# A change to a kernel

A Trainium2 kernel in Tile. Each change is traced through the code before it is run; then its result is given, and at the end why.

## The inputs

From the reference program:

~~~python
kernel_name = 'mk_gnn_ffn_d2_gnn_r16_0528b3'
~~~

The reference program's inputs, by name, type and shape:

~~~text
x: float32 [3125, 256]
src: int32 [50000]
dst: int32 [50000]
edge_type_16: int32 [50000]
edge_weight1: float32 [50000, 1]
L0_gnn_weight: float32 [16, 256, 256]
L0_ffn_gate_w: float32 [256, 16]
L0_ffn_gate_b: float32 [16]
L0_ffn_w1: float32 [16, 256, 512]
L0_ffn_w2: float32 [16, 256, 512]
L0_ffn_w3: float32 [16, 512, 256]
L1_gnn_W1: float32 [256, 256]
L1_gnn_a_src1: float32 [8, 32]
L1_gnn_a_dst1: float32 [8, 32]
L1_gnn_b1: float32 [256]
L1_gnn_W2: float32 [256, 256]
L1_gnn_a_src2: float32 [8, 32]
L1_gnn_a_dst2: float32 [8, 32]
L1_gnn_b2: float32 [256]
L1_ffn_sW1: float32 [256, 256]
L1_ffn_sb1: float32 [256]
L1_ffn_sW2: float32 [256, 128]
L1_ffn_sb2: float32 [128]
L1_ffn_sW3: float32 [128, 256]
L1_ffn_sb3: float32 [256]
L1_ffn_eW1: float32 [4, 256, 128]
L1_ffn_eb1: float32 [4, 128]
L1_ffn_eW2: float32 [4, 128, 64]
L1_ffn_eb2: float32 [4, 64]
L1_ffn_eW3: float32 [4, 64, 256]
L1_ffn_eb3: float32 [4, 256]
L1_ffn_gW: float32 [256, 4]
L1_ffn_gb: float32 [4]
~~~

## The kernel

This version passes the check below. Parts that the changes do not touch are left out, as marked.

~~~python
from contextlib import ExitStack
import concourse.bass as bass
import concourse.tile as tile
from concourse import mybir
from concourse._compat import with_exitstack
F32 = mybir.dt.float32
BF16 = mybir.dt.bfloat16
I32 = mybir.dt.int32
AF = mybir.ActivationFunctionType
OP = mybir.AluOpType
AX = mybir.AxisListType
PSUM = bass.MemoryType.PSUM
DRAM = bass.MemoryType.DRAM
N = 3125
T = 25
R = 125
D = 256
E = 50000
J = E // R
RELS = 16
H = 8
HD = 32
CT = 17
CE = CT * 128
NC = 416
NG = 4
CG = NC // NG
# ... lines 28 to 33 stand in the diff
EPS = 1e-5
@with_exitstack
def gnn_kernel(ctx: ExitStack, tc: tile.TileContext, a: dict, out: bass.AP):
    nc = tc.nc
    const = ctx.enter_context(tc.tile_pool(name="const", bufs=1))
    res = ctx.enter_context(tc.tile_pool(name="res", bufs=1))
    dram = ctx.enter_context(tc.tile_pool(name="dram", bufs=1, space=DRAM))
    iota_i = const.tile([128, 128], I32, name="iota_i")
    nc.gpsimd.iota(iota_i, pattern=[[1, 128]], base=0, channel_multiplier=-1)
    ident = const.tile([128, 128], F32, name="ident")
    nc.vector.tensor_scalar(ident, iota_i, 0.0, None, op0=OP.is_equal)
    before = const.tile([128, 128], F32, name="before")
    nc.vector.tensor_scalar(before, iota_i, 0.0, None, op0=OP.is_gt)
    iota_r = const.tile([128, 128], F32, name="iota_r")
    nc.gpsimd.iota(iota_r, pattern=[[1, 128]], base=0, channel_multiplier=0,
                   allow_small_or_imprecise_dtypes=True)
    iota_p = const.tile([128, 1], F32, name="iota_p")
    nc.gpsimd.iota(iota_p, pattern=[[0, 1]], base=0, channel_multiplier=1,
                   allow_small_or_imprecise_dtypes=True)
    ones = const.tile([128, 128], F32, name="ones")
    nc.vector.memset(ones, 1.0)
    x_nodes = a["x"].rearrange("(t d) f -> d t f", d=R)
    out_nodes = out.rearrange("(t d) f -> d t f", d=R)
    xr = res.tile([R, T, D], F32, name="xr")
# ... lines 58 to 66 stand in the diff
            nc.scalar.copy(xT[:, k, t0 * R:(t0 + nt) * R], p[:, :nt * R])
# ... lines 68 to 74 stand in the diff
            xc = pool.tile([R, 4, D], F32, name="ln_xc", bufs=2) if xn is None else xn[:, t0:t0 + nt, :]
            sq = pool.tile([R, D], F32, name="ln_sq", bufs=2)
            nc.vector.tensor_reduce(st[:, :nt, 0:1], x, AX.X, OP.add)
            nc.vector.tensor_scalar(st[:, :nt, 1:2], st[:, :nt, 0:1], 1.0 / D, None, op0=OP.mult)
            nc.vector.tensor_sub(xc[:, :nt, :], x, st[:, :nt, 1:2].to_broadcast([R, nt, D]))
            for t in range(nt):
                nc.scalar.activation(sq, xc[:, t, :], AF.Square, accum_out=st[:, t, 2:3])
            nc.vector.tensor_scalar(st[:, :nt, 2:3], st[:, :nt, 2:3], 1.0 / D, EPS, op0=OP.mult, op1=OP.add)
            nc.scalar.activation(st[:, :nt, 3:4], st[:, :nt, 2:3], AF.Sqrt)
# ... lines 84 to 90 stand in the diff
            out=dst, out_offset=None, in_=table,
            in_offset=bass.IndirectOffsetOnAxis(ap=idx, axis=0))
    def after_all(load, scatters):
        for s in scatters:
            tc.add_manual_dep(load.ins, s.name,
                              mybir.DependencyInfo(mybir.DependencyClass.Sync, mybir.DependencyReason.DATA),
                              reason="all rows")
    def top2(pool, p, n, rev):
        hot, val = [], []
# ... lines 100 to 135 left out
    def blank_slots(pool, used, after=None):
        xs = dram.tile([used * SL, D], F32, name=f"xs{used}")
        zero = pool.tile([128, D], F32, name=f"zero{used}")
# ... lines 139 to 152 left out
            xn = pool.tile([R, T, D], F32, name="xn")
            with ExitStack() as sub:
                sb = sub.enter_context(tc.tile_pool(name="route", bufs=1))
                ps_ln = sub.enter_context(tc.tile_pool(name="ps_ln", bufs=1, space=PSUM))
                xT = sb.tile([128, 2, N], F32, name="xT")
# ... lines 158 to 176 left out
                go = sb.tile([128, n_e, T], F32, name="go")
# ... lines 178 to 198 left out
                base = sb.tile([R, T, n_e], F32, name="base")
# ... lines 200 to 229 left out
                xc = pool.tile([128, nj, D], F32, name="xc", bufs=3)
# ... lines 231 to 249 left out
                p = psum.tile([128, nj, D], F32, name="py", bufs=2)
# ... lines 251 to 290 left out
            xT = pool.tile([128, 2, N], F32, name="xT")
# ... lines 292 to 344 left out
    def in_general(ctx):
        keep = ctx.enter_context(tc.tile_pool(name="keep", bufs=1))
        src_i = keep.tile([128, NC], I32, name="src_i")
        rg_i = keep.tile([128, NC], I32, name="rg_i")
# ... lines 349 to 352 left out
        lo_rows = dram.tile([NC, 128], F32, name="lo_rows")
# ... lines 354 to 405 left out
                run = pool.tile([R, VB, J], F32, name="run", bufs=2)
# ... lines 407 to 411 left out
                part = pool.tile([R, J], F32, name="part", bufs=2)
# ... lines 413 to 421 left out
            lo = pool.tile([R, J], F32, name="lo", bufs=2)
# ... lines 423 to 429 left out
            e_int = srt.tile([R, 3, J], I32, name="e_int")
            for k, name in enumerate(("src", "edge_type_16", "dst")):
                nc.sync.dma_start(e_int[:, k, :], a[name].rearrange("(p j) -> p j", p=R))
            e_w = srt.tile([R, J], F32, name="e_w")
# ... lines 434 to 440 left out
            table = dram.tile([N * RELS, D], F32, name="table")
            ps_t = st.enter_context(tc.tile_pool(name="ps_t", bufs=2, space=PSUM))
            xT = xTp.tile([128, 2, N], F32, name="xT")
# ... lines 444 to 454 left out
            rec = srt.tile([R, J, 4], F32, name="rec", tag="edges")
# ... lines 456 to 485 left out
                    tr = wk.tile([R, RELS // 2 * D], F32, name="tr", bufs=2)
# ... lines 487 to 509 left out
            dst_f = keep.tile([128, NC], F32, name="dst_f")
# ... lines 511 to 516 left out
                oh = wk.tile([128, R], F32, name="oh", bufs=4)
# ... lines 518 to 528 left out
        carry = keep2.tile([H, 4, NC], F32, name="carry")
# ... lines 530 to 535 left out
                p = ps_t.tile([128, NG, 128], F32, name="ptr", bufs=2)
# ... lines 537 to 558 left out
                p = ps_t.tile([H, NC], F32, name="ptr", bufs=2)
# ... lines 560 to 572 left out
        with tc.tile_pool(name="blank", bufs=1) as pool:
            xs = blank_slots(pool, NS)
        experts(xs)
        def attention(pool, xT, w_name, s_name, d_name, l, finish):
# ... lines 577 to 584 left out
                wx = sb.tile([128, 2, D + 2 * H], F32, name="wx")
                nc.sync.dma_start(wx[:, :, :D], a[w_name].rearrange("(k p) o -> p k o", p=128))
                av = sb.tile([128, 2, 2], F32, name="av")
# ... lines 588 to 649 left out
                        rows = sb.tile([R, CB, 128], F32, name="rows", bufs=2)
# ... lines 651 to 669 left out
                        p = ps.tile([128, 4, 128], F32, name="pm")
# ... lines 671 to 677 left out
                    p = ps.tile([H, NC], F32, name="pm")
                    for g in range(NG):
                        nc.tensor.transpose(p[:, g * CG:(g + 1) * CG], v[:, g, :, q], ident[:CG, :CG])
                    run = sb.tile([H, NC], F32, name="run", bufs=2)
# ... lines 682 to 691 left out
                    p = ps.tile([128, NG, H], F32, name="pm")
# ... lines 693 to 704 left out
                        p = ps.tile([128, 4, CG], F32, name="pm")
# ... lines 706 to 713 left out
            with ExitStack() as sub:
                sb = sub.enter_context(tc.tile_pool(name=f"sum{l}", bufs=1))
                ps = sub.enter_context(tc.tile_pool(name=f"ps_sum{l}", bufs=3, space=PSUM))
# ... lines 717 to 726 left out
                    oh = sb.tile([128, R], F32, name="oh", bufs=4)
# ... lines 728 to 743 left out
        with ExitStack() as st:
# ... lines 745 to 751 left out
            xT = pool.tile([128, 2, N], F32, name="xT")
            with tc.tile_pool(name="ln3", bufs=1) as ln, tc.tile_pool(name="ps_ln3", bufs=1, space=PSUM) as ps:
                layernorm_T(ln, ps, xT)
            def elu(sb, acc):
                with tc.tile_pool(name="ps_elu", bufs=1, space=PSUM) as ps:
# ... lines 757 to 772 left out
    def by_tiles(ctx, start_i, hard):
        keep = ctx.enter_context(tc.tile_pool(name="keep_t", bufs=1))
        PARTS = ((0, 6), (6, 12), (12, CT))
        src_i = keep.tile([128, T, CT], I32, name="src_t")
        lo = keep.tile([128, T, CT], F32, name="lo_t")
        step = keep.tile([128, T, CT + 1], BF16, name="step")
        lo_rows = dram.tile([T, CT, 128], BF16, name="lo_rows_t")
        flip_i = keep.tile([128, 128], I32, name="flip_i")
        nc.gpsimd.iota(flip_i, pattern=[[1, 128]], base=-127, channel_multiplier=1)
        flip = keep.tile([128, 128], F32, name="flip")
# ... lines 783 to 795 stand in the diff
            nc.vector.tensor_sub(rest[:, 0], src, dst[:, 0, :])
# ... lines 797 to 806 stand in the diff
                    nc.sync.dma_start(w_rel[:, k, r0:r0 + 8], a["L0_gnn_weight"]
                                      [r0:r0 + 8, k * 128:(k + 1) * 128, :].rearrange("r p o -> p r o"))
                if r0 == 0:
                    load_x(1, 5)
# ... lines 811 to 821 stand in the diff
                             (e_int[0], a["src"].rearrange("(p j) -> p j", p=R)),
# ... lines 823 to 838 stand in the diff
                nc.vector.memset(start, float(E))
                nc.vector.tensor_copy(start[:, :T], p[0:1, :])
                nc.vector.tensor_copy(hard[:, T:T + 1], start[:, 0:1])
                nc.vector.memset(start[:, 0:1], 0.0)
                nc.vector.tensor_copy(start_i, start[:, :T])
                nc.vector.tensor_sub(hard[:, :T], start[:, 1:], start[:, :T])
                nc.vector.tensor_scalar(hard[:, :T], hard[:, :T], float(CE), None, op0=OP.is_gt)
                rec = sb.tile([R, J, 4], F32, name="rec_t")
                nc.vector.tensor_copy(rec[:, :, 3], dst_f[:, 1:])
                for k in range(2):
                    nc.vector.tensor_copy(rec[:, :, k], e_int[k])
                nc.vector.tensor_copy(rec[:, :, 2], e_w)
                blank = sb.tile([128, CT, 4], F32, name="blank_t")
                nc.gpsimd.memset(blank, 0.0)
                nc.gpsimd.memset(blank[:, :, 3:4], -1.0)
                nc.gpsimd.dma_start(recs[E:, :].rearrange("(q c) k -> q (c k)", q=128),
# ... lines 855 to 874 stand in the diff
                nc.vector.tensor_scalar(step[:, :, 1:CT], step[:, :, 1:CT], NEG, None, op0=OP.mult)
                p = ps.tile([T, 2, 128], F32, name="p_tr", bufs=3)
                for k, i in ((0, 0), (1, CT - 1)):
                    nc.tensor.transpose(p[:, k, :], lo[:, :, i], ident)
# ... lines 879 to 885 left out
                cm = sb.tile([T, 4, 128], BF16, name="cm")
                for k, j, o in ((0, joins[:, :128], cm), (1, joins[:, 1:], cm[:, :, ::-1])):
                    on = sb.tile([T, 128], F32, name="on", bufs=2)
# ... lines 889 to 895 stand in the diff
                    p = ps.tile([107, 128], F32, name="p_tr", bufs=3)
# ... lines 897 to 909 stand in the diff
                    off = sb.tile([128, H], F32, name="off", bufs=2)
                    nc.vector.tensor_scalar(off, iota_r[:, :H], -float(HD), iota_p, op0=OP.mult, op1=OP.add)
# ... lines 912 to 918 left out
                for k in range(2):
# ... lines 920 to 925 left out
                    for m in range(2):
                        nc.tensor.matmul(p, wT[:, m, :], ab[:, m].rearrange("p k h -> p (k h)"),
# ... lines 928 to 936 stand in the diff
                    p = ps.tile([R, 2 * D], F32, name="p_tr", bufs=3)
                    for k in range(2):
                        m = nc.tensor.matmul(p, xT[:, k, t * R:(t + 1) * R],
                                             w_rel[:, k, r0:r0 + 2, :].rearrange("p r o -> p (r o)"),
                                             start=(k == 0), stop=(k == 1))
                    nc.scalar.copy(tr[:, 2 * q * D:(2 * q + 2) * D], p)
# ... lines 943 to 954 stand in the diff
                    for half in range(2):
                        tr = tb.tile([R, RELS // 2 * D], F32, name="tr", bufs=2)
                        m = half_of_table(t, half, tr)
# ... lines 958 to 964 stand in the diff
                                i = 9 + 4 * (t // 3)
# ... lines 966 to 979 stand in the diff
            pool = st.enter_context(tc.tile_pool(name="moe_t", bufs=1))
# ... lines 981 to 996 stand in the diff
                                  zero[:, None, :].to_broadcast([128, (c1 - c0) * SL // 128, D]))
# ... lines 998 to 1001 left out
            nc.sync.dma_start(gb, bass.AP(tensor=a["L0_ffn_gate_b"].tensor, offset=a["L0_ffn_gate_b"].offset,
# ... lines 1003 to 1010 stand in the diff
                b.k, b.t0, b.n, b.used, b.xs = k, t0, n, USED[k], xs[k]
                b.ys = dram.tile([b.used * SL, D], F32, name=f"ys{k}")
                b.tot, b.mean, b.sq, b.rstd = (pool.tile([R, n], F32, name=f"ln2_{i}{k}") for i in range(4))
                batches.append(b)
# ... lines 1015 to 1056 stand in the diff
                nc.vector.tensor_scalar(w.b.mean[:, i:i + 1], w.b.tot[:, i:i + 1], -1.0 / D, None, op0=OP.mult)
                w.xn = pool.tile([R, D], F32, name="xn", bufs=T - TA)
                nc.scalar.activation(w.xn, x, AF.Identity, bias=w.b.mean[:, i:i + 1])
# ... lines 1060 to 1066 left out
            def turn(w, p):
                turned = p[:, 256:256 + 2 * R].rearrange("p (k r) -> p k r", k=2)
                for k in range(2):
                    nc.tensor.transpose(turned[:, k, :], w.xn[:, k * 128:(k + 1) * 128], ident[:R, :R])
                w.xT = pool.tile([128, 2, R], F32, name="xT", bufs=2)
                nc.scalar.copy(w.xT, turned)
# ... lines 1073 to 1077 left out
            def routing(b):
# ... lines 1079 to 1097 left out
                for k in range(2):
# ... lines 1099 to 1109 left out
                    val.append(v)
                    if k == 0:
                        q = small("top_rest", n_e)
# ... lines 1113 to 1119 stand in the diff
                                 both.rearrange("p t e -> p (t e)"), start=True, stop=True)
                nc.tensor.matmul(p_tot.rearrange("p t e -> p (t e)"), ones[:R, :],
# ... lines 1122 to 1134 left out
                go = by_expert("go")
# ... lines 1136 to 1208 left out
                u.xc = pool.tile([128, nj, D], F32, name="xc", bufs=3)
# ... lines 1210 to 1231 left out
                    u.py = ps.tile([128, nj, D], F32, name="py")
# ... lines 1233 to 1269 left out
            def fetch_back(w):
                w.y = []
                for k in range(2):
                    y = pool.tile([R, D], F32, name="y", bufs=6)
                    in_turn(gather(y, w.b.ys, w.b.pos[k][:, w.i:w.i + 1]))
                    w.y.append(y)
            def add_back(w):
                for k in range(2):
# ... lines 1278 to 1284 stand in the diff
                nc.scalar.mul(h, p[:R, :D + 2 * H], w.b.rstd[:, w.i:w.i + 1])
                nc.sync.dma_start(tabs[0][w.t * R:(w.t + 1) * R, :], h[:, :DX])
                in_parts(pool, ad1[:, w.t], h[:, DX:])
            def back_beside(b):
# ... lines 1289 to 1291 left out
                for w in b.items:
# ... lines 1293 to 1298 left out
                    yield
                factors(b, 0, b.n)
# ... lines 1301 to 1307 stand in the diff
                        yield
            def back_alone(b):
                for w in b.items[:3]:
                    fetch_back(w)
                for k in range(b.n + 2):
                    if k + 3 < b.n:
                        fetch_back(b.items[k + 3])
                    if k < b.n:
                        add_back(b.items[k])
# ... lines 1317 to 1323 stand in the diff
                for _ in range(n):
                    try:
                        next(steps)
                    except StopIteration:
                        return False
                return True
# ... lines 1330 to 1367 stand in the diff
                while take(route, 1):
                    take(slot_steps, 1)
# ... lines 1370 to 1377 left out
        with ExitStack() as st:
            pool = st.enter_context(tc.tile_pool(name="gat_t", bufs=1))
            ps = st.enter_context(tc.tile_pool(name="ps_gat_t", bufs=2, space=PSUM))
            fixed = st.enter_context(tc.tile_pool(name="fixed_g", bufs=1, space=PSUM))
            fx = fixed.tile([128, 128 + D], F32, name="fx")
            iota_ps, bias_ps = fx[:, :R], fx[:R, 128:]
# ... lines 1384 to 1400 left out
            def fetch(w):
                w.g = []
                for k, (i0, i1) in enumerate(PARTS):
                    g = pool.tile([128, i1 - i0, DX], F32, name=f"g{k}", bufs=2)
                    for i in range(i0, i1):
                        gather(g[:, i - i0, :], w.h_tab, src_i[:, w.t, i:i + 1])
                    w.g.append(g)
            def fetch_rows(w):
                w.rows = pool.tile([R, CT * 128], BF16, name="rows", bufs=2)
                nc.sync.dma_start(w.rows, bass.AP(tensor=lo_rows.tensor, offset=lo_rows.offset + w.t * CE,
                                                  ap=[[0, R], [1, CE]]))
                w.cm = pool.tile([H, 4, 128], BF16, name="cm", bufs=3)
# ... lines 1413 to 1432 left out
                w.oh = pool.tile([128, CT, R], F32, name="oh", bufs=2)
# ... lines 1434 to 1436 left out
                run = pool.tile([H, 2, 128], F32, name="run", bufs=2)
# ... lines 1438 to 1476 left out
            def summed(w, k):
                if k == 0:
                    w.p = ps.tile([R, DX], F32, name="p_sum")
                i0, i1 = PARTS[k]
                for i in range(i0, i1):
                    nc.tensor.matmul(w.p, w.oh[:, i, :], w.m[k][:, i - i0, :], start=(i == 0), stop=(i == CT - 1))
# ... lines 1483 to 1569 left out
                xT = pool.tile([128, 2, R], F32, name="xT", bufs=3)
# ... lines 1571 to 1749 left out
            def run(s, *steps):
# ... lines 1751 to 1755 left out
            def end(s):
                run(s, (6, finish), (4, shared_out), (0, normalize), (1, gates), (2, choice), (3, shares))
            with tc.manual_schedule():
# ... lines 1759 to 1772 stand in the diff
            in_general(st)
_INS = [
    "x", "src", "dst", "edge_type_16", "edge_weight1", "L0_gnn_weight", "L0_ffn_gate_w", "L0_ffn_gate_b",
# ... lines 1776 to 1795 left out
~~~

## The check

Each version is built for the chip and then run in the instruction-level simulator with its race detector on. The run must end, and the outputs must be finite and agree with the reference within bounds. A version can fail by a data race, a semaphore race, a deadlock, NaN or inf, wrong values, a read of memory that it has not written, or a refusal by the build. The simulator fills memory that was never written with NaN and refuses most reads of bytes that still belong to an earlier tile. Tile gives a tile its slot at its first write; tiles of one tag take their slots in the order in which the code first writes them, while other ready work may be reordered; a deadlock over slots is found when the kernel is built. The race detector takes semaphore waits and drains, with what follows from them, as order. Queue order serves between TensorE's matmuls and transposes, except in the row-tile case below; on another engine it does not order a compute instruction's write after an earlier compute instruction's read, whatever the distance. It also counts as data races, when nothing orders them, two engines on one PSUM bank and 32-partition quadrant, reads included; two matmuls from different row tiles of one tiling mode into one bank and quadrant; and two Pool instructions in which different Q7 cores both read or both write the same 16 partitions, the cores being counted from each operand's start partition. A wait on an engine's compute instruction covers its earlier compute instructions. Most reads of SBUF or PSUM bytes last written under another tensor's name are refused, padding included.

## Change 1, to the kernel above

~~~diff
--- before.py
+++ after.py
@@ -28,6 +28,9 @@
 VB = 5
 SL = 256
 NS = (2 * N - RELS) // SL + RELS
+SA = 11
+CA, CB = 8, 10
+CP = CA + CB
 TA = 11
 USED = (19, 22)
 NEG = -1.0e38
@@ -58,9 +61,9 @@
     def load_x(t0, t1):
         nc.sync.dma_start(xr[:, t0:t1, :], x_nodes[:, t0:t1, :])
     load_x(0, 1)
-    def transpose_nodes(src, xT, psum, t0, nt):
+    def transpose_nodes(src, xT, psum, t0, nt, bufs=2):
         for k in range(2):
-            p = psum.tile([128, 4 * R], F32, name="ptr", bufs=2)
+            p = psum.tile([128, 4 * R], F32, name="ptr", bufs=bufs)
             for t in range(nt):
                 nc.tensor.transpose(p[:, t * R:(t + 1) * R], src[:, t, k * 128:(k + 1) * 128],
                                     ident[:R, :R])
@@ -68,7 +71,7 @@
     def layernorm_T(*args):
         for _ in layernorm_groups(*args):
             pass
-    def layernorm_groups(pool, psum, xT, xn=None):
+    def layernorm_groups(pool, psum, xT, xn=None, bufs=2):
         for t0, nt in [(0, 1)] + [(t, 4) for t in range(1, T, 4)]:
             x = xr[:, t0:t0 + nt, :]
             st = pool.tile([R, 4, 4], F32, name="ln_st", bufs=2)
@@ -84,7 +87,7 @@
             nc.vector.reciprocal(st[:, :nt, 3:4], st[:, :nt, 3:4])
             nc.vector.tensor_mul(xc[:, :nt, :], xc[:, :nt, :], st[:, :nt, 3:4].to_broadcast([R, nt, D]))
             yield
-            transpose_nodes(xc, xT, psum, t0, nt)
+            transpose_nodes(xc, xT, psum, t0, nt, bufs)
             yield
     def gather(dst, table, idx):
         return nc.gpsimd.indirect_dma_start(
@@ -783,13 +786,30 @@
         nc.vector.tensor_scalar(flip, flip_i, 0.0, None, op0=OP.is_equal)
         carry = dram.tile([T, 4, 128], BF16, name="carry_t")
         recs = dram.tile([E + CE, 4], F32, name="recs")
-        table = dram.tile([N * RELS, D], F32, name="table_t")
+        tables = [dram.tile([n * R * RELS, D], F32, name=f"table_t{k}") for k, n in enumerate((SA, T - SA))]
         DX = D + H
         ad1 = keep.tile([R, T, 3, H], BF16, name="ad1")
         wk_st = ctx.enter_context(ExitStack())
         wk = wk_st.enter_context(tc.tile_pool(name="wk_t", bufs=1))
-        rg_i = wk.tile([128, T, CT], I32, name="rg_t")
-        w_e = wk.tile([128, T, CT], F32, name="w_t")
+        wk_ps = wk_st.enter_context(tc.tile_pool(name="ps_wk_t", bufs=1, space=PSUM))
+        rg_i = wk.tile([128, T, CP], I32, name="rg_t")
+        lo_p = wk.tile([128, T, CP], F32, name="lo_p")
+        w_p = wk.tile([128, T, CP], F32, name="w_p")
+        zero = wk.tile([128, D], F32, name="zero")
+        nc.gpsimd.memset(zero, 0.0)
+        iota_b = wk.tile([128, 128], BF16, name="iota_b")
+        nc.vector.tensor_copy(iota_b, iota_r)
+        held = wk_ps.tile([128, 512], F32, name="held")
+        nc.vector.tensor_copy(held[:, :64], iota_b.bitcast(F32))
+        lanes_ps = held[:, :64].bitcast(BF16)
+        iota_ps = lanes_ps[:, :R]
+        W0 = 64 + T * CA
+        def held_weights(h, t0, t1):
+            if h == 0:
+                return held[:, 64 + t0 * CA:64 + t1 * CA].rearrange("q (t i) -> q t i", i=CA)
+            if t0 == T - 1:
+                return held[:, 64:64 + CB].rearrange("q (t i) -> q t i", i=CB)
+            return held[:, W0 + t0 * CB:W0 + t1 * CB].rearrange("q (t i) -> q t i", i=CB)
         def in_parts(pool, dst, src):
             rest = pool.tile([R, 2, H], F32, name="rest", bufs=2)
             nc.vector.tensor_copy(dst[:, 0, :], src)
@@ -797,10 +817,67 @@
             nc.vector.tensor_copy(dst[:, 1, :], rest[:, 0])
             nc.vector.tensor_sub(rest[:, 1], rest[:, 0], dst[:, 1, :])
             nc.vector.tensor_copy(dst[:, 2, :], rest[:, 1])
+        class Item:
+            pass
+        rels = []
+        for h in range(2):
+            for t in range(T):
+                r = Item()
+                r.n, r.h, r.t = len(rels), h, t
+                r.parts = ((0, 4), (4, 8)) if h == 0 else ((8, 13), (13, 18))
+                rels.append(r)
+        sums_of = []
+        def in_turn(g):
+            tc.stamp_issue_order_token(g.ins, "rows")
+            return g
+        def fetch(r, k, stamp=False):
+            if k == 0:
+                r.g, r.rows = [], []
+            i0, i1 = r.parts[k]
+            g = wk.tile([128, 5, D], F32, name="g", bufs=6)
+            rows = [gather(g[:, i - i0, :], tables[r.h], rg_i[:, r.t, i:i + 1]) for i in range(i0, i1)]
+            if stamp:
+                for x in rows:
+                    in_turn(x)
+            n = 2 * r.n + k
+            if n >= 6:
+                after_all(rows[0], [sums_of[n - 6]])
+            r.g.append(g)
+            r.rows.append([x.ins for x in rows])
+        def hot(r, k):
+            i0, i1 = r.parts[k]
+            if k == 0:
+                r.oh = []
+            full = [128, i1 - i0, R]
+            oh = wk.tile([128, 5, R], F32, name="oh", bufs=4)
+            o = oh[:, :i1 - i0]
+            c0 = CA * r.h
+            nc.vector.tensor_tensor(o, lo_p[:, r.t, i0:i1, None].to_broadcast(full),
+                                    iota_ps[:, None, :].to_broadcast(full), OP.is_equal)
+            nc.vector.tensor_mul(o, o, held_weights(r.h, r.t, r.t + 1)[:, 0, i0 - c0:i1 - c0, None].to_broadcast(full))
+            r.oh.append(oh)
+        def summed(r, k):
+            if k == 0:
+                r.p = wk_ps.tile([128, 512], F32, name="sum", bufs=2)
+            i0, i1 = r.parts[k]
+            for i in range(i0, i1):
+                m = nc.tensor.matmul(r.p[:R, :D], r.oh[k][:, i - i0, :], r.g[k][:, i - i0, :],
+                                     start=(i == r.parts[0][0]), stop=(i == r.parts[1][1] - 1))
+                if i == i0:
+                    after_all(m, r.rows[k])
+            sums_of.append(m.ins)
+        def half_summed(r):
+            for k in range(2):
+                summed(r, k)
+                fetch(rels[r.n + 2], k)
+                hot(rels[r.n + 1], k)
+            summed_up(r)
+        def summed_up(r):
+            nc.vector.tensor_add(xr[:, r.t, :], xr[:, r.t, :], r.p[:R, :D])
         with ExitStack() as mk:
-            ps = mk.enter_context(tc.tile_pool(name="ps_t", bufs=2, space=PSUM))
+            ps = mk.enter_context(tc.tile_pool(name="ps_t", bufs=1, space=PSUM))
+            tb = mk.enter_context(tc.tile_pool(name="tb_t", bufs=1))
             sb = mk.enter_context(tc.tile_pool(name="mk_t", bufs=1))
-            tb = mk.enter_context(tc.tile_pool(name="tb_t", bufs=1))
             w_rel = tb.tile([128, 2, RELS, D], F32, name="w_rel_t")
             for r0 in range(0, RELS, 8):
                 for k in range(2):
@@ -811,11 +888,11 @@
             load_x(5, 9)
             xT = tb.tile([128, 2, N], F32, name="xT_t")
             ln = mk.enter_context(tc.tile_pool(name="ln1_t", bufs=1))
-            dst_i = sb.tile([R, J], I32, name="dst_i")
-            last_i = sb.tile([R, 1], I32, name="last_i")
-            e_int = [sb.tile([R, J], I32, name=f"e_int{k}_t") for k in range(2)]
-            e_w = sb.tile([R, J], F32, name="e_w_t")
-            def load_edges(after):
+            def load_edges(sb, after):
+                dst_i = sb.tile([R, J], I32, name="dst_i")
+                last_i = sb.tile([R, 1], I32, name="last_i")
+                e_int = [sb.tile([R, J], I32, name=f"e_int{k}_t") for k in range(2)]
+                e_w = sb.tile([R, J], F32, name="e_w_t")
                 nc.vector.memset(last_i, -1)
                 for d, x in ((dst_i, a["dst"].rearrange("(p j) -> p j", p=R)),
                              (last_i[1:R, :], a["dst"].rearrange("(p j) -> p j", p=R)[:R - 1, J - 1:J]),
@@ -823,16 +900,19 @@
                              (e_int[1], a["edge_type_16"].rearrange("(p j) -> p j", p=R)),
                              (e_w, a["edge_weight1"].rearrange("(p j) o -> p (j o)", p=R))):
                     after_all(nc.gpsimd.dma_start(d, x), [after])
-            def edge_records():
+                return dst_i, last_i, e_int, e_w
+            def edge_records(sb, dst_i, last_i, e_int, e_w):
                 dst_f = sb.tile([R, J + 1], F32, name="dst_f")
                 nc.vector.tensor_copy(dst_f[:, 1:], dst_i)
                 nc.vector.tensor_copy(dst_f[:, 0:1], last_i)
-                m = sb.tile([R, T, J], BF16, name="m_lie")
-                for t in range(1, T):
-                    nc.vector.tensor_scalar(m[:, t, :], dst_f[:, 1:], float(R * t), None, op0=OP.is_lt)
-                nc.vector.tensor_tensor(m[:, 0, :], dst_f[:, 1:], dst_f[:, :J], OP.is_lt)
                 counts = sb.tile([R, T], F32, name="counts_lie")
-                nc.vector.tensor_reduce(counts, m, AX.X, OP.add)
+                for t0 in range(0, T, 5):
+                    m = sb.tile([R, 5, J], BF16, name="m_lie", bufs=2)
+                    for t in range(max(t0, 1), t0 + 5):
+                        nc.vector.tensor_scalar(m[:, t - t0, :], dst_f[:, 1:], float(R * t), None, op0=OP.is_lt)
+                    if t0 == 0:
+                        nc.vector.tensor_tensor(m[:, 0, :], dst_f[:, 1:], dst_f[:, :J], OP.is_lt)
+                    nc.vector.tensor_reduce(counts[:, t0:t0 + 5], m, AX.X, OP.add)
                 p = ps.tile([R, T], F32, name="p_tr", bufs=3)
                 nc.tensor.matmul(p, ones[:R, :R], counts, start=True, stop=True)
                 start = sb.tile([1, T + 1], F32, name="start")
@@ -855,20 +935,104 @@
                                     blank.rearrange("q c k -> q (c k)"))
                 nc.gpsimd.dma_start(recs[:E, :].rearrange("(p j) k -> p (j k)", p=R),
                                     rec.rearrange("p j k -> p (j k)"))
-            def edges_of_tiles():
-                rt = sb.tile([128, T, CT, 4], F32, name="rt")
+            def tile_edges(name, dt=F32, w=(), sb=sb):
+                return sb.tile([128, T, CT, *w], dt, name=name)
+            def edges_of_tiles(sp):
+                rt, row0 = tile_edges("rt", w=(4,), sb=sp), tile_edges("row0", sb=sp)
+                nc.gpsimd.iota(row0, pattern=[[R, T], [0, CT]], base=0, channel_multiplier=0,
+                               allow_small_or_imprecise_dtypes=True)
                 for t in range(T):
                     e0 = nc.gpsimd.value_load(start_i[0:1, t:t + 1], min_val=0, max_val=E)
                     nc.gpsimd.dma_start(rt[:, t].rearrange("q i k -> q (i k)"),
                                       recs[bass.ds(e0, CE), :].rearrange("(q i) k -> q (i k)", q=128))
+                return rt, row0
+            def places(sp, rt, row0):
+                nc.vector.tensor_sub(lo, rt[:, :, :, 3], row0)
+                own = tile_edges("own", sb=sp)
+                nc.vector.tensor_scalar(own, lo, 0.0, None, op0=OP.is_ge)
+                nc.vector.scalar_tensor_tensor(own, lo, float(R), own, op0=OP.is_lt, op1=OP.mult)
+                of = [tile_edges(f"of{h}", sb=sp) for h in range(2)]
+                nc.vector.scalar_tensor_tensor(of[0], rt[:, :, :, 0], float(SA * R), own, op0=OP.is_lt, op1=OP.mult)
+                nc.vector.tensor_sub(of[1], own, of[0])
+                go = tile_edges("go_t", sb=sp)
+                nc.vector.memset(go, 1.0)
+                nc.vector.memset(go[:, :, 0:1], 0.0)
+                run = [tile_edges(f"run{h}_t", sb=sp) for h in range(2)]
+                p = ps.tile([128, 512], F32, name="pm")
+                for h in range(2):
+                    nc.vector.tensor_tensor_scan(*(v.rearrange("q t i -> q (t i)") for v in (run[h], go, of[h])),
+                                                 0.0, OP.mult, OP.add)
+                    last = sp.tile([128, T], F32, name="last_t", bufs=2)
+                    nc.vector.tensor_copy(last, run[h][:, :, CT - 1])
+                    nc.tensor.matmul(p[:, h * T:(h + 1) * T], before, last, start=True, stop=True)
+                    nc.tensor.matmul(p[:, (2 + h) * T:(3 + h) * T], ones, last, start=True, stop=True)
+                yield
+                for h, (c0, c) in enumerate(((0, CA), (CA, CB))):
+                    nc.vector.tensor_tensor(run[h], run[h], p[:, h * T:(h + 1) * T, None].to_broadcast([128, T, CT]),
+                                            OP.add)
+                    nc.vector.tensor_scalar(hard[:, T + 3 + h * T:T + 3 + (h + 1) * T],
+                                            p[0:1, (2 + h) * T:(3 + h) * T], 128.0 * c, None, op0=OP.is_gt)
+                    nc.vector.scalar_tensor_tensor(of[h], run[h], 128.0 * c, of[h], op0=OP.is_le, op1=OP.mult)
+                    nc.vector.scalar_tensor_tensor(run[h], run[h], 128.0 * c0, of[h], op0=OP.add, op1=OP.mult)
+                place = tile_edges("place", I32, sb=sp)
+                nc.vector.scalar_tensor_tensor(place, run[0], -1.0, run[1], op0=OP.add, op1=OP.add)
+                part = tile_edges("part_i", I32, sb=sp)
+                for dst, n, op in ((lane, 127, OP.bitwise_and), (chunk, 7, OP.arith_shift_right)):
+                    nc.vector.tensor_scalar(part, place, n, None, op0=op)
+                    nc.vector.tensor_copy(dst, part)
+                yield
+                nc.vector.scalar_tensor_tensor(own, rt[:, :, :, 0], float(RELS), rt[:, :, :, 1],
+                                               op0=OP.mult, op1=OP.add)
+                nc.vector.scalar_tensor_tensor(place, of[1], -float(SA * R * RELS), own, op0=OP.mult, op1=OP.add)
+                for k, (n, op) in enumerate(((8, OP.arith_shift_right), (255, OP.bitwise_and))):
+                    nc.vector.tensor_scalar(part, place, n, None, op0=op)
+                    nc.vector.tensor_copy(along[:, :, :, k], part)
+                nc.vector.tensor_copy(along[:, :, :, 2], lo)
+                nc.vector.tensor_copy(along[:, :, :, 3], rt[:, :, :, 2])
+                nc.vector.tensor_sub(go, rt[:, :, :, 2], along[:, :, :, 3])
+                nc.vector.tensor_copy(along[:, :, :, 4], go)
+                nc.vector.tensor_sub(go, go, along[:, :, :, 4])
+                nc.vector.tensor_copy(along[:, :, :, 5], go)
                 nc.vector.tensor_copy(src_i, rt[:, :, :, 0])
-                nc.vector.scalar_tensor_tensor(rg_i, rt[:, :, :, 0], float(RELS), rt[:, :, :, 1],
-                                               op0=OP.mult, op1=OP.add)
-                nc.vector.tensor_copy(w_e, rt[:, :, :, 2])
-                row0 = sb.tile([128, T, CT], F32, name="row0")
-                nc.gpsimd.iota(row0, pattern=[[R, T], [0, CT]], base=0, channel_multiplier=0,
-                               allow_small_or_imprecise_dtypes=True)
-                nc.vector.tensor_sub(lo, rt[:, :, :, 3], row0)
+                yield
+            def sent(sp):
+                made = []
+                for t in range(T + 2):
+                    if t > 1 and (t % 4 == 1 or t == T + 1):
+                        t1 = t - 1
+                        t0 = (t1 - 1) // 4 * 4
+                        v = p[:, :(t1 - t0) * CP * 6].rearrange("q (c f) -> q c f", f=6)
+                        def of_tiles(x):
+                            return x[:, t0:t1].rearrange("q t c -> q (t c)")
+                        low = sp.tile([128, 4 * CP], F32, name="low")[:, :(t1 - t0) * CP]
+                        nc.vector.tensor_copy(low, v[:, :, 1])
+                        nc.vector.scalar_tensor_tensor(of_tiles(rg_i), v[:, :, 0], 256.0, low,
+                                                       op0=OP.mult, op1=OP.add)
+                        nc.vector.tensor_copy(of_tiles(lo_p), v[:, :, 2])
+                        nc.vector.tensor_reduce(of_tiles(w_p), v[:, :, 3:], AX.X, OP.add)
+                        nc.vector.tensor_copy(held_weights(0, t0, t1), w_p[:, t0:t1, :CA])
+                        if t0 < T - 1:
+                            nc.vector.tensor_copy(held_weights(1, t0, t1), w_p[:, t0:t1, CA:])
+                    if t < T:
+                        to = sp.tile([128, CT, 128], BF16, name="to_lane", bufs=2)
+                        nc.vector.tensor_tensor(to, lane[:, t, :, None].to_broadcast([128, CT, 128]),
+                                                lanes_ps[:, None, :].to_broadcast([128, CT, 128]), OP.is_equal)
+                        at = sp.tile([128, CT, CP], BF16, name="at_chunk", bufs=2)
+                        nc.vector.tensor_tensor(at, chunk[:, t, :, None].to_broadcast([128, CT, CP]),
+                                                lanes_ps[:, None, :CP].to_broadcast([128, CT, CP]), OP.is_equal)
+                        rec = sp.tile([128, CT, CP, 6], BF16, name="rec_p", bufs=2)
+                        nc.vector.tensor_mul(rec, at[:, :, :, None].to_broadcast([128, CT, CP, 6]),
+                                             along[:, t, :, None, :].to_broadcast([128, CT, CP, 6]))
+                        made.append((to, rec))
+                    if 0 < t <= T:
+                        if t % 4 == 1:
+                            p = ps.tile([128, 512], F32, name="pm")
+                        to, rec = made[t - 1]
+                        c = (t - 1) % 4 * CP * 6
+                        for i in range(CT):
+                            nc.tensor.matmul(p[:, c:c + CP * 6], to[:, i, :], rec[:, i].rearrange("q c f -> q (c f)"),
+                                             start=(i == 0), stop=(i == CT - 1))
+                    yield
             def edge_changes():
                 nc.vector.memset(step, NEG)
                 nc.vector.tensor_tensor(step[:, :, 1:CT], lo[:, :, 1:], lo[:, :, :CT - 1], OP.not_equal)
@@ -889,7 +1053,7 @@
                     nc.vector.tensor_mul(on, j, one)
                     nc.vector.tensor_scalar(o[:, k, :], on, -NEG, NEG, op0=OP.mult, op1=OP.add)
                     nc.vector.tensor_scalar(o[:, 2 + k, :], j, -NEG, NEG, op0=OP.mult, op1=OP.add)
-                nc.gpsimd.dma_start(carry, cm)
+                nc.sync.dma_start(carry, cm)
                 lo_v = lo.rearrange("q t i -> q (t i)")
                 for c0 in range(0, T * CT, 107):
                     cn = min(107, T * CT - c0)
@@ -897,13 +1061,13 @@
                     nc.tensor.transpose(p[:cn, :], lo_v[:, c0:c0 + cn], ident)
                     lo_b = sb.tile([107, 128], BF16, name="lo_b", bufs=4)
                     nc.vector.tensor_copy(lo_b[:cn], p[:cn])
-                    nc.gpsimd.dma_start(lo_rows.rearrange("t i q -> (t i) q")[c0:c0 + cn], lo_b[:cn])
+                    nc.sync.dma_start(lo_rows.rearrange("t i q -> (t i) q")[c0:c0 + cn], lo_b[:cn])
             def weights(l):
                 wx = keep.tile([128, 2, D + 2 * H], F32, name=f"wx{l}")
-                nc.gpsimd.dma_start(wx[:, :, :D], a[f"L1_gnn_W{l}"].rearrange("(k p) o -> p k o", p=128))
+                nc.sync.dma_start(wx[:, :, :D], a[f"L1_gnn_W{l}"].rearrange("(k p) o -> p k o", p=128))
                 av = sb.tile([128, 2, 2], F32, name="av", bufs=2)
                 for k, name in enumerate((f"L1_gnn_a_src{l}", f"L1_gnn_a_dst{l}")):
-                    nc.gpsimd.dma_start(av[:, :, k], a[name].rearrange("h c -> (h c)")
+                    nc.sync.dma_start(av[:, :, k], a[name].rearrange("h c -> (h c)")
                                       .rearrange("(m p) -> p m", p=128), allow_slow_non_contiguous=True)
                 ab = sb.tile([128, 2, 2, H], F32, name="ab", bufs=2)
                 for m in range(2):
@@ -928,9 +1092,10 @@
                                          start=(m == 0), stop=(m == 1))
                     nc.scalar.copy(wx[:, k, D:], p)
                 return wx
-            table_v = table.rearrange("(t d r) f -> t d (r f)", d=R, r=RELS)
+            table_v = [x.rearrange("(t d r) f -> t d (r f)", d=R, r=RELS) for x in tables]
             def half_of_table(t, half, tr):
-                parts = 2 if t == T - 1 else 1
+                parts = 2 if t in (SA - 1, T - 1) else 1
+                rows = table_v[0][t] if t < SA else table_v[1][t - SA]
                 made = []
                 for q in range(RELS // 4):
                     r0 = half * (RELS // 2) + 2 * q
@@ -943,12 +1108,16 @@
                     n = RELS // 4 // parts
                     if (q + 1) % n == 0:
                         c = slice((q + 1 - n) * 2 * D, (q + 1) * 2 * D)
-                        nc.sync.dma_start(table_v[t, :, half * RELS // 2 * D:(half + 1) * RELS // 2 * D][:, c], tr[:, c])
+                        nc.sync.dma_start(rows[:, half * RELS // 2 * D:(half + 1) * RELS // 2 * D][:, c], tr[:, c])
                     made.append(m.ins)
                 return made[-1]
+            def take_one(steps):
+                next(steps, None)
+            lane, chunk = tile_edges("lane"), tile_edges("chunk")
+            along = tile_edges("along", BF16, (6,))
             wx = []
             with tc.manual_schedule():
-                rows_of = layernorm_groups(ln, ps, xT)
+                rows_of = layernorm_groups(ln, ps, xT, bufs=1)
                 next(rows_of)
                 next(rows_of)
                 for t in range(T):
@@ -958,7 +1127,9 @@
                         if half == 0:
                             if t == 0:
                                 next(rows_of)
-                                load_edges(m)
+                                short = ExitStack()
+                                sp = short.enter_context(tc.tile_pool(name="edges_t", bufs=1))
+                                loaded = load_edges(sp, m)
                             elif t in (2, 5, 8, 12, 15):
                                 next(rows_of)
                             elif t in (1, 4, 7, 10):
@@ -966,14 +1137,39 @@
                                 load_x(i, i + 4)
                         elif t in (0, 3, 7, 10, 14, 17):
                             next(rows_of)
-                    if t == 3:
-                        edge_records()
-                    elif t == 6:
-                        edges_of_tiles()
-                    elif t == 11:
+                        if t >= 7:
+                            take_one(sending)
+                            if t < SA and half == 0:
+                                take_one(sending)
+                        n = 2 * (t - SA) + half
+                        if n == 0:
+                            for r in rels[:2]:
+                                for k in range(2):
+                                    fetch(r, k)
+                                    if r.n == 0:
+                                        hot(r, k)
+                        elif n > 2:
+                            half_summed(rels[n - 3])
+                    if t == 2:
+                        edge_records(sp, *loaded)
+                        short.close()
+                        sp = short.enter_context(tc.tile_pool(name="places_t", bufs=1))
+                    elif t == 3:
+                        placing = places(sp, *edges_of_tiles(sp))
+                    elif t in (5, 6):
+                        take_one(placing)
+                        if t == 6:
+                            take_one(placing)
+                            short.close()
+                            sp = short.enter_context(tc.tile_pool(name="sent_t", bufs=1))
+                            sending = sent(sp)
+                    elif t == 22:
                         edge_changes()
-                    elif t in (18, 20):
+                    elif t in (19, 21):
                         wx.append(weights(len(wx) + 1))
+                for r in rels[2 * (T - SA) - 3:T]:
+                    half_summed(r)
+                short.close()
             wx1, wx2 = wx
         tabs = [dram.tile([N, DX], F32, name=f"h_tab{l}_t") for l in (1, 2)]
         with ExitStack() as st:
@@ -981,16 +1177,7 @@
             ps = st.enter_context(tc.tile_pool(name="ps_moe_t", bufs=1, space=PSUM))
             n_e, hid = a["L0_ffn_w1"].shape[0], a["L0_ffn_w1"].shape[2]
             nh, nj = hid // 128, SL // 128
-            held = ps.tile([128, 512], F32, name="held")
-            w_ps = held[:, :T * CT].rearrange("p (t i) -> p t i", t=T)
-            nc.vector.tensor_copy(w_ps, w_e)
-            iota_b = pool.tile([128, R + 1], BF16, name="iota_b")
-            nc.vector.tensor_copy(iota_b, iota_r[:, :R + 1])
-            pairs = held[:, T * CT:T * CT + (R + 1) // 2]
-            nc.vector.tensor_copy(pairs, iota_b.bitcast(F32))
-            iota_ps = pairs.bitcast(BF16)[:, :R]
-            zero = pool.tile([128, D], F32, name="zero")
-            nc.gpsimd.memset(zero, 0.0)
+            nc.vector.tensor_copy(held_weights(1, T - 1, T), w_p[:, T - 1:, CA:])
             xs = [dram.tile([n * SL, D], F32, name=f"xs_t{k}") for k, n in enumerate(USED)]
             def blank(k, c0, c1):
                 nc.sync.dma_start(xs[k][c0 * SL:c1 * SL, :].rearrange("(p a) f -> p a f", p=128),
@@ -1003,8 +1190,6 @@
                                           ap=[[0, R], [1, n_e]]))
             rev = pool.tile([R, n_e], F32, name="rev")
             nc.vector.tensor_scalar(rev, iota_r[:R, :n_e], -1.0, float(n_e), op0=OP.mult, op1=OP.add)
-            class Item:
-                pass
             items, batches = [], []
             for k, (t0, n) in enumerate(((0, TA), (TA, T - TA))):
                 b = Item()
@@ -1015,42 +1200,9 @@
                 for i in range(n):
                     w = Item()
                     w.t, w.b, w.i = t0 + i, b, i
+                    w.r = rels[T + w.t]
                     items.append(w)
                 b.items = items[t0:]
-            def in_turn(g):
-                tc.stamp_issue_order_token(g.ins, "rows")
-                return g
-            last = [[] for _ in PARTS]
-            def fetch(w, k):
-                if k == 0:
-                    w.g, w.rows = [], []
-                i0, i1 = PARTS[k]
-                g = pool.tile([128, i1 - i0, D], F32, name=f"g{k}", bufs=3)
-                rows = [in_turn(gather(g[:, i - i0, :], table, rg_i[:, w.t, i:i + 1])) for i in range(i0, i1)]
-                if w.t >= 3:
-                    after_all(rows[0], [last[k][w.t - 3]])
-                w.g.append(g)
-                w.rows.append([r.ins for r in rows])
-            def hot(w, k):
-                i0, i1 = PARTS[k]
-                if k == 0:
-                    w.oh = []
-                full = [128, i1 - i0, R]
-                oh = pool.tile(full, F32, name=f"oh{k}", bufs=2)
-                nc.vector.tensor_tensor(oh, lo[:, w.t, i0:i1, None].to_broadcast(full),
-                                        iota_ps[:, None, :].to_broadcast(full), OP.is_equal)
-                nc.vector.tensor_mul(oh, oh, w_ps[:, w.t, i0:i1, None].to_broadcast(full))
-                w.oh.append(oh)
-            def summed(w, k):
-                if k == 0:
-                    w.p = ps.tile([128, 512], F32, name="sum", bufs=2)
-                i0, i1 = PARTS[k]
-                for i in range(i0, i1):
-                    m = nc.tensor.matmul(w.p[:R, :D], w.oh[k][:, i - i0, :], w.g[k][:, i - i0, :],
-                                         start=(i == 0), stop=(i == CT - 1))
-                    if i == i0:
-                        after_all(m, w.rows[k])
-                last[k].append(m.ins)
             def centred(w):
                 x, i = xr[:, w.t, :], w.i
                 nc.vector.tensor_reduce(w.b.tot[:, i:i + 1], x, AX.X, OP.add)
@@ -1113,7 +1265,7 @@
                         nc.vector.scalar_tensor_tensor(q, o, -4.0, e, op0=OP.mult, op1=OP.add)
                 both = small("both", n_e)
                 nc.vector.tensor_add(both, hots[0], hots[1])
-                p = ps.tile([128, 512], F32, name="sum", bufs=2)
+                p = wk_ps.tile([128, 512], F32, name="sum", bufs=2)
                 p_bef = p[:R, :n * n_e].rearrange("p (t e) -> p t e", t=n)
                 p_tot = p[:, 256:256 + n * n_e].rearrange("p (t e) -> p t e", t=n)
                 nc.tensor.matmul(p_bef.rearrange("p t e -> p (t e)"), before[:R, :R],
@@ -1278,7 +1430,7 @@
                     nc.vector.scalar_tensor_tensor(xr[:, w.t, :], w.y[k], w.b.wt[k][:, w.i, :], xr[:, w.t, :],
                                                    op0=OP.mult, op1=OP.add)
             def first_hidden(w):
-                p = ps.tile([128, 512], F32, name="sum", bufs=2)
+                p = wk_ps.tile([128, 512], F32, name="sum", bufs=2)
                 for k in range(2):
                     nc.tensor.matmul(p[:R, :D + 2 * H], w.xT[:, k, :], wx1[:, k, :], start=(k == 0), stop=(k == 1))
                 h = pool.tile([R, D + 2 * H], F32, name="h", bufs=2)
@@ -1301,7 +1453,7 @@
                 yield
                 for k in range(b.n + 1):
                     if k < b.n:
-                        turn(b.items[k], ps.tile([128, 512], F32, name="sum", bufs=2))
+                        turn(b.items[k], wk_ps.tile([128, 512], F32, name="sum", bufs=2))
                         yield
                     if k:
                         first_hidden(b.items[k - 1])
@@ -1317,7 +1469,7 @@
                         centred(b.items[k])
                     if 0 < k <= b.n:
                         factors(b, k - 1, k)
-                        turn(b.items[k - 1], ps.tile([128, 512], F32, name="sum", bufs=2))
+                        turn(b.items[k - 1], wk_ps.tile([128, 512], F32, name="sum", bufs=2))
                     if k > 1:
                         first_hidden(b.items[k - 2])
             def take(steps, n):
@@ -1330,38 +1482,33 @@
             ET = mybir.EngineType
             with tc.manual_schedule(engines={ET.PE, ET.DVE, ET.Activation, ET.SP}):
                 slot_steps = pieces()
-                for k in range(len(PARTS)):
-                    fetch(items[0], k)
-                    hot(items[0], k)
-                for k in range(len(PARTS)):
-                    fetch(items[1], k)
                 route, routed = routing(batches[0]), None
                 for s, w in enumerate(items):
                     if 1 <= s < 12:
                         k, c = (0, 4 * (s - 1)) if s < 6 else (1, 4 * (s - 6))
                         blank(k, c, min(c + 4, USED[k]))
-                    for k in range(len(PARTS)):
-                        summed(w, k)
+                    for k in range(2):
+                        summed(w.r, k)
                         if s + 2 < T:
-                            fetch(items[s + 2], k)
+                            fetch(items[s + 2].r, k, True)
                         if s + 1 < T:
-                            hot(items[s + 1], k)
+                            hot(items[s + 1].r, k)
                         if s > 1 and k == 0:
                             logits(items[s - 2])
-                        if s and k == 2:
-                            turn(items[s - 1], w.p)
-                        if s > TA and routed is None and not take(route, 5):
+                        if s and k == 1:
+                            turn(items[s - 1], w.r.p)
+                        if s > TA and routed is None and not take(route, 8):
                             routed = s
                             take(slot_steps, 1)
                         if routed is not None and s > routed + 2:
-                            take(slot_steps, (2, 3, 2)[k])
-                    nc.vector.tensor_add(xr[:, w.t, :], xr[:, w.t, :], w.p[:R, :D])
+                            take(slot_steps, 2)
+                    summed_up(w.r)
                     centred(w)
                     if routed is not None and s == routed + 2:
                         take(slot_steps, 11)
                 logits(items[-2])
                 take(slot_steps, 2)
-                turn(items[-1], ps.tile([128, 512], F32, name="sum", bufs=2))
+                turn(items[-1], wk_ps.tile([128, 512], F32, name="sum", bufs=2))
                 take(slot_steps, 2)
                 logits(items[-1])
                 route = routing(batches[1])
@@ -1759,14 +1906,14 @@
                 layer(tabs[1], ads[1], biases[1], residual, *[lambda w: None] * 3, slot, end, 7)
     tiles = ctx.enter_context(tc.tile_pool(name="tiles", bufs=1))
     start_i = tiles.tile([1, T], I32, name="start_i")
-    hard = tiles.tile([1, T + 3], F32, name="hard")
+    hard = tiles.tile([1, 3 * T + 3], F32, name="hard")
     with ExitStack() as st:
         by_tiles(st, start_i, hard)
     h = tiles.tile([1, 1], F32, name="h_lie")
     nc.vector.tensor_reduce(h, hard, AX.X, OP.add)
     hard_i = tiles.tile([1, 1], I32, name="hard_i")
     nc.vector.tensor_copy(hard_i, h)
-    how = nc.values_load(hard_i[0:1, 0:1], min_val=0, max_val=E + T + 2)
+    how = nc.values_load(hard_i[0:1, 0:1], min_val=0, max_val=E + 3 * T + 2)
     with tc.If(how > 0):
         load_x(0, T)
         with ExitStack() as st:
~~~

### Trace

1. The hunks, in order.
- Constants: SA=11, CA=8, CB=10, CP=18.
- `transpose_nodes` and `layernorm_groups` take `bufs` for tag `ptr`.
- `table` becomes two DRAM tiles of 11 and 14 node tiles.
- Pool `wk_t` gains `lo_p`, `w_p`, `zero`, `iota_b`, tags `g` (6) and `oh` (4). PSUM pool `ps_wk_t` holds `held` (1 bank) and `sum` (2).
- `rels` has 50 items, h-major; `fetch`, `hot`, `summed` move before the table build.
- Edge loading moves to short-lived pools; `counts_lie` is built in groups of five.
- `places` and `sent` compact edges per half by one-hot matmuls.
- Several DMAs move from gpsimd to sync.
- The schedule interleaves the sums of half 0, t=0..24, with the table build.
- The expert phase uses `rels[25+t]`; `hard` grows to 3T+3.

2. PSUM banks in the table phase. `ps_wk_t` has 1+2 = 3. `ps_t` now has default bufs 1: `ptr` 1 through `bufs=1`, `p_tr` 3, `pm` 1, so 5. The total is 8. A `pm` of [128,512] F32 is one bank; `p_tr` as [R,2*D] is 512 floats, one bank. `p_tr` at [T,2,128] is also one bank. The weights code, partly left out, names tags not all visible; the total at 8 leaves no room for a further tag, and the printed lines show none. In the expert phase, `ps` previously had `held` and `sum` 2; now they sit in `wk_ps`, so that sum stays equal.

3. Does `held` hold everything? Columns 0..63 carry 128 bf16 lane numbers. Half 0: 64 + 25*8 = 264 = W0. Half 1 for t 0..23: 264 + 240 = 504 ≤ 512. Tile 24 of half 1 goes to 64..73, over half 0's tile 0 and part of tile 1, written after the table phase by `held_weights(1, T - 1, T)`. Is half 0 finished there? `rels[2*14-3:25]` = rels[25:25], empty if the loop consumed all. The loop reaches n = 27, giving rels[24]; n from 3 gives rels[0]. So all of half 0 is done. However `half_summed(rels[24])` calls `hot(rels[25])`, half 1 tile 0, reading columns 264..273, written earlier. The overwrite of 64..73 follows the reads on DVE; Tile tracks the same tensor. All on the Vector engine; Tile supplies waits.

4. Does `held_weights` for groups fit its callers? In `sent`, groups end at t-1 = 4,8,...,24,25. At t=5: t%4==1, t1=4, t0=0. At t=25: 25%4==1, t1=24, t0=20. At t=26 = T+1: t1=25, t0=24. So t0=24=T-1 last, and `held_weights(0,24,25)` is 64+192..64+200, h==0 branch first. Half 1 is skipped there. Correct.

5. Is `p` in `sent` read before reallocation? At step t=5, the read of `p` happens first, with matmul for tile 3 done at step t=4; then `0 < t` and 5%4==1 allocates a new `p` and fills tile 4. At t=26 the read covers tile 24, filled at step 25. Step t=1 allocates for tile 0. Columns: (t-1)%4*108, max 324+108 = 432 ≤ 512. Start flags: each tile's group opens after the earlier one closes, in disjoint columns; clearing bits does not change finished data. `sent` is a generator, so `p` is local to it. The list `made` retains tiles with bufs 2: `to` of t is first written at step t before the matmul of t-1; slots t and t-1 are both live, and the slot of t-2 was consumed at step t-1. No cycle.

6. How many `sent` steps run before half 0 needs them? T+2 = 27 steps. `take_one(sending)` runs for t>=7 in each half; for t<11 and half 0 an extra one. From t=7..10: 3 each, 12 steps (t index 0..11). Tile 8-step reads up to t1=8 (step 9). At t=11 half 0: step 12, then n=0 fetches rels[0], rels[1]. `rg_i` for tiles 0..7 is written. Afterwards 2 steps per t: t=11 half 1 gives step 13 (tiles 8..11 written). n=3 is t=12 half 1: step 15; `half_summed(rels[0])` fetches rels[2]. At general n the step is 12+n and rels[n-1] is fetched, needing tile n-1 written. Step 25 (n=13) writes tiles 20..23; n=14 writes 24. At n=24 rels[23] is needed: fine. At n=11: step 23, rels[10], tiles through 19 by step 21. At n=9: rels[8], step 21 has tiles 0..19. At n=5: step 17 has 12..15. `hot` needs less. Good. At n=26 `fetch(rels[25])` is half 1, tile 0, and n=27 fetches rels[26], tile 1 of half 1.

7. Is table 1 complete when half 1 is first gathered? rels[25] is fetched in `half_summed(rels[23])`, n=26, which is t=24 half 0. Table 1 is complete only after t=24 half 1's write. The call sits after `half_of_table` for half 0 only. In program order, n=26 (t=24, half=0) fetches from `tables[1]` before the DMA for half 1 of t=24 is traced. A gather reads the whole table by dependency; tracing it before the last write means no RAW on that write, only a WAR.
- n for t=24, half 0: 2*(24-11)+0 = 26. `elif n > 2: half_summed(rels[n - 3])` gives rels[23]. Its fetch is `rels[r.n + 2]` = rels[25], h=1, t=0.
- Indentation must be tested: the diff shows `if half == 0: ... elif t in (0, 3, ...)`, then `if t >= 7` at the same level, inside the half loop. `n = 2 * (t - SA) + half` confirms that it is in the half loop.

8. Consequence of step 7. The first part of rels[25] gathers with `tables[1]` while rows of t=24, relations 8..15, are unwritten. `tr` half 1 is written afterwards by `rows[:, 2048:4096]`. The tile's later write would be a WAR against the gather, if Tile takes the indirect source as the whole table, so the write waits and the gather certainly reads rows that hold NaN, should any edge with src in tile 24 and relation ≥ 8 point into dst tile 0. With 2000 edges per tile, about 1/25 of them have src in tile 24: 80, and half of these have relation ≥ 8: 40. They are spread over 10 chunks, 20 in the first 5.

9. Is the count of n rechecked? T=25, SA=11. n=0 at t=11 half 0: fetch rels[0], rels[1], needing table 0 full: written at t=10. n=1,2: nothing. n=3: rels[0] summed, rels[2] fetched. n=25 (t=23, half 1): rels[22] summed, rels[24] fetched. n=26: rels[23] summed, rels[25] fetched. n=27 (t=24, half 1, after its table half): rels[24] summed, rels[26] fetched. So rels[25], two parts, precedes the last half-table's DMAs by one half. The post-loop slice `rels[2 * (T - SA) - 3:T]` = rels[25:25] is empty, which matches a loop written to finish exactly at n=27.

10. Could anything hold the gather back? `after_all(rows[0], [sums_of[n - 6]])` with item 25: n=50, sums_of[44], an earlier matmul, the first part of rels[22]. That orders it after slot reuse only, not after the sync-queue write. No manual dependency names the last table writes. The write's DMA is on `nc.sync` and comes later in trace order, so the edge runs from gather to write, or there is none. With an edge from gather to write the gather meets unwritten bytes.

11. Remaining places. `hard` columns: T+3+h*T .. 3T+3 = 78, in bounds; T+1 and T+2 are set elsewhere in left-out lines. `part` shifts an I32 `place`, whose -1 for unsent edges gives lane 127 and chunk -1, matching no chunk. bf16 parts: rg up to 14*125*16 = 28000, high 109, low 255, exact; `lo` out of range is multiplied by a zero one-hot. Unfilled slots get rg 0, weight 0, in bounds. `pm` in `places` and the copied lanes are written under their own names. `g` slot count 6: fetch of item r+2 part k reuses the slot of item r-1 part k, whose sum is complete; no cycle.

12. Weighing. Slots, banks and `sent` timing close by their arithmetic. The fault is the gather of `rels[25]` from `tables[1]` one half-table before the table is complete. DRAM never written is NaN, so the forecast is a read of memory that was never written, met as such by the simulator's gather; NaN in the sums or a race with the later write are the lesser possibilities.

Verdict before the run: it reads memory that it has not written, or goes out of bounds (chance of passing: 8 in 100).

### Result

The version produced NaN or inf.

~~~text
NonfiniteError: table_t1_96 has 1024 nan elements, 3.125% of the runs that the gather moves
~~~

## Trying a fix

Step 7 found it. `table_t1_96` is `tables[1]`; 1024 NaN elements are four 256-wide rows of a 128-row gather, from `fetch(rels[25], 0)` at n = 26. Relations 8..15 of tile 24 come later. A lag of four summings moves that fetch behind them.

~~~diff
--- before.py
+++ after.py
@@ -1149,6 +1149,6 @@
                                     if r.n == 0:
                                         hot(r, k)
-                        elif n > 2:
-                            half_summed(rels[n - 3])
+                        elif n > 3:
+                            half_summed(rels[n - 4])
                     if t == 2:
                         edge_records(sp, *loaded)
@@ -1168,5 +1168,5 @@
                     elif t in (19, 21):
                         wx.append(weights(len(wx) + 1))
-                for r in rels[2 * (T - SA) - 3:T]:
+                for r in rels[2 * (T - SA) - 4:T]:
                     half_summed(r)
                 short.close()
~~~

Now n = 27 sums `rels[23]` and fetches `rels[25]`, after both halves of tile 24 are traced, so the gather depends on every write to `tables[1]`. The loop after it sums `rels[24]` and fetches `rels[26]`. Items keep their order, slot counts and `sums_of` indices, and the records of `sent` are ready earlier relative to use. No space is added. What remains is a second fault in left-out lines of the expert phase that the NaN hid. Chance of passing: 80 in 100.

The patched version passed the check.

The run confirms that the lag of four cures the fault; the patched version was not run on a chip. Nothing in the message names `fetch(rels[25], 0)`: part 0 is an inference, since part 1 was fetched at n = 26 too. No second fault showed. With the patch each summing of half 0 comes one half-table later, and that of `rels[24]` follows the loop.

## Why change 1 failed

The rule, from the code and the stated check: without a manual dependency, a gather can depend only on writes traced before it, and in the simulator never-written DRAM is filled with NaN. `after_all(rows[0], [sums_of[n - 6]])` adds only a matmul. Before the change the gathers, in the later expert phase, came after the whole table. A chip would be harmed by the failing order: the rows not yet stored would hold whatever DRAM had, giving wrong sums (not run).

The trace in hindsight. Steps 7 and 9 decided it: the forecast's cause is the real one. Its kind differs slightly, since step 12 expected the check to object to the read and ranked "NaN in the sums" as a lesser possibility; the message reports NaN in the gathered rows themselves. Step 8's "spread over 10 chunks, 20 in the first 5" is false on its own assumption: 2000·14/25 = 1120 edges of half 1 fill 8.75 compacted chunks, so the first five hold 640 of them, about 23 such rows. That is about 4.6 in one gather of 128 rows, close to what was reported; the even spread of edges was a guess. Steps 2 and 11 rested partly on left-out lines. The pass of the patched version settles, for the simulator, the doubts about banks and `g` slots.

To carry over. When gathers are interleaved with the building of their own table, compute the loop index of the first gather from each table, including prefetch distance, and compare it with the last store to that table.
